# A change to a kernel

A Trainium2 kernel in Tile for eight cores. Each change is traced through the code before it is run; then its result is given, and at the end why.

## The inputs

From the reference program:

~~~python
kernel_name = 'mk_decoder_preln_d1_seqx_r4_672255'
~~~

The reference program's inputs, by name, type and shape, before any split over the cores:

~~~text
x: bfloat16 [32, 112, 256]
ctx_1024: bfloat16 [32, 375, 256]
L0_attn_W_qkv: bfloat16 [256, 768]
L0_attn_W_out: bfloat16 [256, 256]
L0_xattn_Wq: bfloat16 [256, 256]
L0_xattn_Wkv: bfloat16 [256, 512]
L0_xattn_Wo: bfloat16 [256, 256]
L0_xattn_rel_bias: bfloat16 [32, 16]
L0_ffn_router_w: bfloat16 [8, 256]
L0_ffn_gate_w: bfloat16 [8, 256, 512]
L0_ffn_gate_b: bfloat16 [8, 512]
L0_ffn_up_w: bfloat16 [8, 256, 512]
L0_ffn_up_b: bfloat16 [8, 512]
L0_ffn_down_w: bfloat16 [8, 512, 256]
L0_ffn_down_b: bfloat16 [8, 256]
~~~

## The kernel

This version passes the check below. Lines that stand in the diff are not repeated here, as marked.

~~~python
import numpy as np
import ml_dtypes
import concourse.bass as bass
from concourse import mybir
BF = mybir.dt.bfloat16
F32 = mybir.dt.float32
AF = mybir.ActivationFunctionType
OP = mybir.AluOpType
AX = mybir.AxisListType
PSUM = bass.MemoryType.PSUM
B, S, D, KC, H = 4, 112, 256, 375, 16
T = B * S
CH = [(0, 128), (128, 128), (256, 119)]
RUNS = [[15, 0], [14, 21], [13, 48], [12, 66], [11, 80], [10, 89], [9, 96], [8, 100], [7, 104], [6, 105], [5, 106],
        [4, 107], [3, 108], [2, 109], [1, 110], [0, 111], [17, 112], [18, 113], [19, 114], [20, 115], [21, 116],
        [22, 117], [23, 118], [24, 119], [25, 123], [26, 127], [27, 134], [28, 143], [29, 157], [30, 175], [31, 202]]
NF = 512
ORDER = [8 * g + 2 * r + p for r in range(4) for g in range(2) for p in range(2)]
def input_shard_spec():
    sh = (("core_a", "core_b", "hbm"), None, None)
    return {"x": sh, "ctx_1024": sh}
def _table(parts):
    off, o = {}, 0
    for n, a in parts.items():
        off[n] = (o, a.shape[1])
        o += a.shape[1]
    return np.concatenate(list(parts.values()), 1).astype(ml_dtypes.bfloat16), off
def _consts():
    c = {}
    c["ident"] = np.eye(128, dtype=np.float32)
    j = np.zeros((128, 112), np.float32)
    j[np.arange(112), 111 - np.arange(112)] = 1
    c["rev"] = j
    pm = np.zeros((128, 512), np.float32)
    col = np.arange(256)
    pm[:, :256] = (col // 16) % 2 == 0
    pm[:, 256:] = (col // 16) % 2 == 1
# ... lines 38 to 44 stand in the diff
        i1 = RUNS[n + 1][1] if n + 1 < len(RUNS) else NF
        oh[bk, i0:i1] = 1
    d["oh"] = oh
    sel = np.zeros((32, 8 * 128), np.float32)
    for e in range(8):
        sel[e, e * 128:(e + 1) * 128] = 1
    d["sel"] = sel
    return _table(c), _table(d)
def kernel(tc, ins, outs):
    nc = tc.nc
    (cb_np, off), (db_np, off2) = _consts()
    cdram = nc.inline_tensor(cb_np, name="cbtab")
    ddram = nc.inline_tensor(db_np, name="dbtab")
    fscr = nc.dram_tensor("fscr", [H, NF], BF)
    x, ctx = ins["x"], ins["ctx_1024"]
    V, A, G, PE = nc.vector, nc.scalar, nc.gpsimd, nc.tensor
    with tc.tile_pool(name="per", bufs=1) as per, tc.tile_pool(name="wk", bufs=2) as wk:
        x_sb = per.tile([S, B, D], BF, name="x_sb")
        nc.sync.dma_start(out=x_sb[:], in_=x.rearrange("b s d -> s b d"))
        relb = per.tile([32, H], BF, name="relb")
        nc.scalar.dma_start(out=relb[:], in_=ins["L0_xattn_rel_bias"][:, :])
        cb2 = per.tile([32, db_np.shape[1]], BF, name="cb2")
        nc.scalar.dma_start(out=cb2[:], in_=ddram[:, :])
        cb = per.tile([128, cb_np.shape[1]], BF, name="cb")
        nc.sync.dma_start(out=cb[:], in_=cdram[:, :])
        wqkv = per.tile([128, 2, 768], BF, name="wqkv")
        nc.scalar.dma_start(out=wqkv[:], in_=ins["L0_attn_W_qkv"].rearrange("(k p) n -> p k n", p=128))
        A.preload_act_table_set("natural_log_exp_and_others")
        ctx_sb = per.tile([128, 12, D], BF, name="ctx_sb")
        cf = ctx.rearrange("b k d -> (b k) d")
        nc.sync.dma_start(out=ctx_sb[:, 0:4, :], in_=cf[0:512, :].rearrange("(c p) d -> p c d", p=128))
        wkv = per.tile([128, 2, 512], BF, name="wkv")
        nc.sync.dma_start(out=wkv[:], in_=ins["L0_xattn_Wkv"].rearrange("(k p) n -> p k n", p=128))
        w256 = {}
        for n in ["L0_xattn_Wq", "L0_attn_W_out", "L0_xattn_Wo"]:
            w256[n] = per.tile([128, 2, 256], BF, name=n)
            nc.sync.dma_start(out=w256[n][:], in_=ins[n].rearrange("(k p) n -> p k n", p=128))
        nc.sync.dma_start(out=ctx_sb[:, 4:8, :], in_=cf[512:1024, :].rearrange("(c p) d -> p c d", p=128))
        nc.sync.dma_start(out=ctx_sb[:, 8:11, :], in_=cf[1024:1408, :].rearrange("(c p) d -> p c d", p=128))
        nc.sync.dma_start(out=ctx_sb[:92, 11, :], in_=cf[1408:1500, :])
        rw = per.tile([8, D], BF, name="rw")
        nc.sync.dma_start(out=rw[:], in_=ins["L0_ffn_router_w"][:, :])
        gbr = per.tile([64, 128], BF, name="gbr")
        nc.sync.dma_start(out=gbr[:32, :], in_=ins["L0_ffn_gate_b"].rearrange("e (c p) -> (e c) p", p=128))
        nc.sync.dma_start(out=gbr[32:, :], in_=ins["L0_ffn_up_b"].rearrange("e (c p) -> (e c) p", p=128))
        db = per.tile([8, D], BF, name="db")
        nc.sync.dma_start(out=db[:], in_=ins["L0_ffn_down_b"][:, :])
        wg = per.tile([128, 8, 2, 512], BF, name="wg")
        wu = per.tile([128, 8, 2, 512], BF, name="wu")
        wd = per.tile([128, 8, 4, 256], BF, name="wd")
        for e in range(8):
            nc.sync.dma_start(out=wg[:, e], in_=ins["L0_ffn_gate_w"][e].rearrange("(k p) f -> p k f", p=128))
            nc.sync.dma_start(out=wu[:, e], in_=ins["L0_ffn_up_w"][e].rearrange("(k p) f -> p k f", p=128))
            nc.sync.dma_start(out=wd[:, e], in_=ins["L0_ffn_down_w"][e].rearrange("(k p) f -> p k f", p=128))
        def C(n, p=128):
            o, w = off[n]
            return cb[:p, o:o + w]
        def C2(n, p=32):
            o, w = off2[n]
            return cb2[:p, o:o + w]
        ident, rev, cm0 = C("ident"), C("rev", 112), C("cmask", S)
        eps = per.tile([128, 1], F32, name="eps")
        V.memset(eps[:], 1e-5)
        identf = per.tile([112, 112], F32, name="identf")
        va = per.tile([S, B, H, 17], BF, name="va")
        vx = per.tile([128, B, 3, H, 17], BF, name="vx")
        ctxT = per.tile([128, 2, 1536], BF, name="ctxT")
        kxT = per.tile([128, 2, 1536], BF, name="kxT")
# ... lines 113 to 119 stand in the diff
        pcount = [0]
        EBm = per.tile([128, 3, H, S], BF, name="EBm")
        x2 = per.tile([S, B, D], F32, name="x2")
        x3 = per.tile([S, B, D], F32, name="x3")
        wqm = per.tile([128, 2, 2, 256], BF, name="wqm")
        wxm = per.tile([128, 2, 2, 256], BF, name="wxm")
        q2 = per.tile([128, 2, B, 2, S], BF, name="q2")
        kT = per.tile([128, 2, T], BF, name="kT")
        xnT = per.tile([128, 2, T], BF, name="xnT")
        xn3T = per.tile([128, 2, T], BF, name="xn3T")
        rwT = per.tile([128, 2, 8], F32, name="rwT")
        gub = per.tile([128, 64], F32, name="gub")
# ... lines 132 to 190 stand in the diff
                    i = 4 * i4 + j
                    n = 128 if i < 11 else 92
# ... lines 193 to 283 stand in the diff
                m8 = wk.tile([S, 8], F32, name="m8")
# ... lines 285 to 368 stand in the diff
                    cc.remote_dma_broadcast_einops(every[:], y_sb[:].rearrange("p b d -> p (b d)"), remote_sem=recv, repeat="R p f -> S p R f")
                    cc.wait_inc(recv, 16, acquire=[every[:]])
                if nb == 2:
                    for r in range(8):
# ... lines 373 to 376 stand in the diff
~~~

## The check

Each version is built for the chip and then run in the instruction-level simulator with its race detector on. The run must end, and the outputs must be finite and agree with the reference within bounds. A version can fail by a data race, a semaphore race, a deadlock, NaN or inf, wrong values, a read of memory that it has not written, or a refusal by the build. The simulator fills memory that was never written with NaN and refuses most reads of bytes that still belong to an earlier tile. Tile gives a tile its slot at its first write; tiles of one tag take their slots in the order in which the code first writes them, while other ready work may be reordered; a deadlock over slots is found when the kernel is built. The race detector takes semaphore waits and drains, with what follows from them, as order. Queue order serves between TensorE's matmuls and transposes, except in the row-tile case below; on another engine it does not order a compute instruction's write after an earlier compute instruction's read, whatever the distance. It also counts as data races, when nothing orders them, two engines on one PSUM bank and 32-partition quadrant, reads included; two matmuls from different row tiles of one tiling mode into one bank and quadrant; and two Pool instructions in which different Q7 cores both read or both write the same 16 partitions, the cores being counted from each operand's start partition. A wait on an engine's compute instruction covers its earlier compute instructions. Most reads of SBUF or PSUM bytes last written under another tensor's name are refused, padding included.

## Change 1, to the kernel above

~~~diff
--- before.py
+++ after.py
@@ -38,7 +38,7 @@
     c["pm"] = pm
     k = np.arange(128)[:, None]
     q = np.arange(112)[None, :]
-    c["cmask"] = ((k <= q) & (k > q - 64)).astype(np.float32)
+    c["cmask"] = np.tile(np.where((k <= q) & (k > q - 64), 0.0, -1e30), (1, 4)).astype(np.float32)
     d = {}
     oh = np.zeros((32, NF), np.float32)
     for n, (bk, i0) in enumerate(RUNS):
@@ -113,7 +113,7 @@
         G.memset(va[:, :, :, 16:17], 1.0)
         G.memset(vx[:, :, :, :, 16:17], 1.0)
         G.memset(ctxT[:, :, 1500:], 0.0)
-        NP = 5
+        NP = 6
         Pbuf = [per.tile([128, H * S + 16], BF, name=f"P{i}") for i in range(NP)]
         for p in Pbuf:
             G.memset(p[:, H * S:], 0.0)
@@ -132,59 +132,75 @@
         gates = per.tile([S, B, 8], F32, name="gates")
         gT = per.tile([8, T + 16], BF, name="gT")
         G.memset(gT[:, T:], 0.0)
-        for par in range(2):
-            for wm, src in ((wqm, wqkv[:, :, 0:256]),):
-                G.tensor_tensor(out=wm[:, par], in0=src, in1=C("pm")[:, 256 * par:256 * par + 256].unsqueeze(1).to_broadcast([128, 2, 256]), op=OP.mult)
-        def lnorm(src, dst, tagp, eng):
-            st = wk.tile([S, 6], F32, name="st" + tagp)
-            mv = wk.tile([S, 2], F32, name="mv" + tagp)
-            rs = wk.tile([S, 1], F32, name="rs" + tagp)
-            V.bn_stats(out=st[:], in_=src)
-            V.bn_aggr(out=mv[:], in_=st[:])
-            A.activation(out=rs[:], in_=mv[:, 1:2], func=AF.Ln, bias=eps[:S, :], scale=1.0)
-            A.activation(out=rs[:], in_=rs[:], func=AF.Exp, scale=-0.5)
-            eng.tensor_scalar(out=dst, in0=src, scalar1=mv[:, 0:1], scalar2=rs[:, 0:1], op0=OP.subtract, op1=OP.mult)
+        def newton_rsqrt(dst, var, tag, n):
+            vv = wk.tile([S, n], F32, name="nv" + tag)
+            t1 = wk.tile([S, n], F32, name="nt" + tag)
+            I32 = mybir.dt.int32
+            V.tensor_scalar(out=vv[:], in0=var, scalar1=1e-5, scalar2=None, op0=OP.add)
+            V.tensor_scalar(out=t1[:].bitcast(I32), in0=vv[:].bitcast(I32), scalar1=1, scalar2=None, op0=OP.logical_shift_right)
+            V.tensor_scalar(out=dst.bitcast(I32), in0=t1[:].bitcast(I32), scalar1=-1, scalar2=0x5F3759DF, op0=OP.mult, op1=OP.add)
+            for _ in range(3):
+                V.tensor_tensor(out=t1[:], in0=dst, in1=dst, op=OP.mult)
+                V.scalar_tensor_tensor(out=t1[:], in0=t1[:], scalar=-0.5, in1=vv[:], op0=OP.mult, op1=OP.mult)
+                V.scalar_tensor_tensor(out=dst, in0=t1[:], scalar=1.5, in1=dst, op0=OP.add, op1=OP.mult)
+        E = mybir.EngineType
         with tc.tile_pool(name="pS", bufs=2, space=PSUM) as pS, tc.tile_pool(name="pM", bufs=2, space=PSUM) as pM, \
-                tc.tile_pool(name="pO", bufs=2, space=PSUM) as pO:
+                tc.tile_pool(name="pO", bufs=2, space=PSUM) as pO, \
+                tc.manual_schedule(engines={E.PE, E.Activation, E.DVE}):
             def misc(shape, dt):
                 return pM.tile(shape, dt, name="misc")
-            ft = misc([H, NF], F32)
+            evi = [0]
+            def evac(out, in_, eng=None):
+                if eng is None:
+                    eng = "AV"[evi[0] % 2]
+                    evi[0] += 1
+                (A.copy if eng == "A" else V.tensor_copy)(out=out, in_=in_)
+            st1 = per.tile([S, B, 6], F32, name="st1")
+            mv1 = per.tile([S, B, 2], F32, name="mv1")
+            rs1 = per.tile([S, B], F32, name="rs1")
+            for b in range(B):
+                V.bn_stats(out=st1[:, b], in_=x_sb[:, b])
+            for b in range(B):
+                V.bn_aggr(out=mv1[:, b], in_=st1[:, b])
+            A.activation(out=rs1[:], in_=mv1[:, :, 1], func=AF.Ln, bias=eps[:S, :], scale=1.0)
+            A.activation(out=rs1[:], in_=rs1[:], func=AF.Exp, scale=-0.5)
             relp = per.tile([32, 4, 2, 2], BF, name="relp")
             V.tensor_copy(out=relp[:], in_=relb[:].rearrange("b (g r p) -> b r g p", g=2, r=4, p=2))
-            PE.matmul(ft[:], lhsT=relp[:].rearrange("b r g p -> b (r g p)"), rhs=C2("oh"), start=True, stop=True)
-            fsb = per.tile([H, NF], BF, name="fsb")
-            A.activation(out=fsb[:], in_=ft[:], func=AF.Exp)
-            G.dma_start(out=fscr[:, :], in_=fsb[:])
-            for c, (o, n) in enumerate(CH):
-                G.dma_start(out=EBm[:n, c], in_=bass.AP(tensor=fscr, offset=o, ap=[[1, n], [NF, H], [1, S]]))
-            def transp(src, dst, perm):
-                tp = misc([128, 2, S], BF)
-                for k in range(2):
-                    PE.transpose(tp[:, k, :], src[:, 128 * k:128 * k + 128], perm)
-                V.tensor_copy(out=dst, in_=tp[:])
-            for b in range(B):
-                xn = wk.tile([S, D], BF, name="xn")
-                lnorm(x_sb[:, b], xn[:], "1", V)
-                transp(xn, xnT[:, :, b * S:(b + 1) * S], ident[:S, :S])
-            for g in range(2):
-                for par in range(2):
-                    ps = misc([128, 512], F32)
+            for par in range(2):
+                V.tensor_tensor(out=wqm[:, par], in0=wqkv[:, :, 0:256],
+                                in1=C("pm")[:, 256 * par:256 * par + 256].unsqueeze(1).to_broadcast([128, 2, 256]), op=OP.mult)
+                G.tensor_tensor(out=wxm[:, par], in0=w256["L0_xattn_Wq"][:],
+                                in1=C("pm")[:, 256 * par:256 * par + 256].unsqueeze(1).to_broadcast([128, 2, 256]), op=OP.mult)
+            for bb in range(2):
+                tp = misc([128, 2, 2, S], BF)
+                for i in range(2):
+                    b = 2 * bb + i
+                    xn = wk.tile([S, D], BF, name="xn")
+                    V.tensor_scalar(out=xn[:], in0=x_sb[:, b], scalar1=mv1[:, b, 0:1], scalar2=rs1[:, b:b + 1], op0=OP.subtract, op1=OP.mult)
                     for k in range(2):
-                        PE.matmul(ps[:, :T], lhsT=wqm[:, par, k, 128 * g:128 * g + 128], rhs=xnT[:, k, :], start=k == 0, stop=k == 1)
-                    (A.copy if par else V.tensor_copy)(out=q2[:, g, :, par, :], in_=ps[:, :T].rearrange("p (b s) -> p b s", b=B))
+                        PE.transpose(tp[:, k, i, :], xn[:, 128 * k:128 * k + 128], ident[:S, :S])
+                evac(xnT[:, :, 2 * bb * S:2 * (bb + 1) * S], tp[:].rearrange("p k i s -> p k (i s)"))
+            def qkv_q(g, par):
                 ps = misc([128, 512], F32)
                 for k in range(2):
+                    PE.matmul(ps[:, :T], lhsT=wqm[:, par, k, 128 * g:128 * g + 128], rhs=xnT[:, k, :], start=k == 0, stop=k == 1)
+                evac(q2[:, g, :, par, :], ps[:, :T].rearrange("p (b s) -> p b s", b=B))
+            def qkv_k(g):
+                ps = misc([128, 512], F32)
+                for k in range(2):
                     PE.matmul(ps[:, :T], lhsT=wqkv[:, k, 256 + 128 * g:384 + 128 * g], rhs=xnT[:, k, :], start=k == 0, stop=k == 1)
-                (A.copy if g else V.tensor_copy)(out=kT[:, g, :], in_=ps[:, :T])
-            for bb in range(2):
+                evac(kT[:, g, :], ps[:, :T])
+            def qkv_v(bb):
                 ps = misc([S, 2, D], F32)
                 for i in range(2):
                     b = 2 * bb + i
                     for k in range(2):
                         PE.matmul(ps[:, i], lhsT=xnT[:, k, b * S:(b + 1) * S], rhs=wqkv[:, k, 512:], start=k == 0, stop=k == 1)
-                (A.copy if bb else V.tensor_copy)(out=va[:, 2 * bb:2 * bb + 2, :, 0:16], in_=ps[:].rearrange("p i (h d) -> p i h d", h=H))
-            for par in range(2):
-                G.tensor_tensor(out=wxm[:, par], in0=w256["L0_xattn_Wq"][:], in1=C("pm")[:, 256 * par:256 * par + 256].unsqueeze(1).to_broadcast([128, 2, 256]), op=OP.mult)
+                evac(va[:, 2 * bb:2 * bb + 2, :, 0:16], ps[:].rearrange("p i (h d) -> p i h d", h=H))
+            for g in range(2):
+                for par in range(2):
+                    qkv_q(g, par)
+                qkv_k(g)
             def ctx_tr(i4):
                 tp = misc([128, 2, 4, 128], BF)
                 for j in range(4):
@@ -193,91 +209,123 @@
                     for k in range(2):
                         PE.transpose(tp[:, k, j, :n], ctx_sb[:n, i, 128 * k:128 * k + 128], ident[:n, :n])
                 w = 512 if i4 < 2 else 476
-                A.copy(out=ctxT[:, :, 512 * i4:512 * i4 + w], in_=tp[:].rearrange("p k j s -> p k (j s)")[:, :, :w])
-            def ctx_k(i):
+                evac(ctxT[:, :, 512 * i4:512 * i4 + w], tp[:].rearrange("p k j s -> p k (j s)")[:, :, :w], "V")
+            def ctx_k(i, g):
                 o = 512 * i
-                n = 512
-                for g in range(2):
-                    ps = misc([128, 512], F32)
+                ps = misc([128, 512], F32)
+                for k in range(2):
+                    PE.matmul(ps[:], lhsT=wkv[:, k, 128 * g:128 * g + 128], rhs=ctxT[:, k, o:o + 512], start=k == 0, stop=k == 1)
+                evac(kxT[:, g, o:o + 512], ps[:], "A")
+            vxf = vx[:].rearrange("p b c h d -> p (b c) h d")
+            def ctx_v(j):
+                ps = misc([128, 2, D], F32)
+                for ii in range(2):
+                    b, c = divmod(2 * j + ii, 3)
+                    o = b * KC + CH[c][0]
                     for k in range(2):
-                        PE.matmul(ps[:, :n], lhsT=wkv[:, k, 128 * g:128 * g + 128], rhs=ctxT[:, k, o:o + n], start=k == 0, stop=k == 1)
-                    (A.copy if g else V.tensor_copy)(out=kxT[:, g, o:o + n], in_=ps[:, :n])
-            def ctx_v(b):
-                for cs in ((0, 1), (2,)):
-                    ps = misc([128, 2, D], F32)
-                    for ii, c in enumerate(cs):
-                        o = CH[c][0]
-                        for k in range(2):
-                            PE.matmul(ps[:, ii], lhsT=ctxT[:, k, b * KC + o:b * KC + o + 128], rhs=wkv[:, k, 256:], start=k == 0, stop=k == 1)
-                    A.copy(out=vx[:, b, cs[0]:cs[-1] + 1, :, 0:16], in_=ps[:, :len(cs)].rearrange("p i (h d) -> p i h d", h=H))
-            def attend(chunks, scale, mul, On):
-                O = pO.tile([128, H, 17], F32, name="O")
-                nch = len(chunks)
-                for ci, (n, kt, qmk, vv) in enumerate(chunks):
-                    P = Pbuf[pcount[0] % NP]
-                    pcount[0] += 1
-                    for t in range(2):
-                        Sp = pS.tile([128, 2, 512], F32, name="Sp")
-                        for g in range(2):
-                            for rr in range(2):
-                                r = 2 * t + rr
-                                PE.matmul(Sp[:n, rr, 224 * g:224 * g + 224], lhsT=kt(g, r), rhs=qmk(g, r), start=True, stop=True)
-                        A.activation(out=P[:n, t * 896:(t + 1) * 896].rearrange("p (a c) -> p a c", a=2),
-                                     in_=Sp[:n, :, :448], func=AF.Exp, scale=scale)
-                    m, eng = mul(ci, n)
-                    eng.tensor_tensor(out=P[:n, :H * S].rearrange("p (h s) -> p h s", h=H),
-                                      in0=P[:n, :H * S].rearrange("p (h s) -> p h s", h=H), in1=m, op=OP.mult)
-                    for pos in range(H):
-                        h = ORDER[pos]
-                        PE.matmul(O[:, h, :], lhsT=P[:n, pos * S:pos * S + 128], rhs=vv(h), start=ci == 0 and pos == 0,
-                                  stop=ci == nch - 1, skip_group_check=True)
+                        PE.matmul(ps[:, ii], lhsT=ctxT[:, k, o:o + 128], rhs=wkv[:, k, 256:], start=k == 0, stop=k == 1)
+                evac(vxf[:, 2 * j:2 * j + 2, :, 0:16], ps[:].rearrange("p i (h d) -> p i h d", h=H), "A")
+            def ctx_gen():
+                for i in range(3):
+                    ctx_tr(i)
+                    yield
+                    for g in range(2):
+                        ctx_k(i, g)
+                        yield
+                    for j in ((0,), (1, 2), (3, 4, 5))[i]:
+                        ctx_v(j)
+                        yield
+            def bias_gen():
+                ft = misc([H, NF], F32)
+                PE.matmul(ft[:], lhsT=relp[:].rearrange("b r g p -> b (r g p)"), rhs=C2("oh"), start=True, stop=True)
+                fsb = per.tile([H, NF], BF, name="fsb")
+                A.activation(out=fsb[:], in_=ft[:], func=AF.Exp)
+                G.dma_start(out=fscr[:, :], in_=fsb[:])
+                for c, (o, n) in enumerate(CH):
+                    G.dma_start(out=EBm[:n, c], in_=bass.AP(tensor=fscr, offset=o, ap=[[1, n], [NF, H], [1, S]]))
+                yield
+                V.tensor_copy(out=identf[:], in_=ident[:112, :112])
+                tb = misc([128, 2, 8], BF)
+                for k in range(2):
+                    PE.transpose(tb[:, k, :], rw[:, 128 * k:128 * k + 128], ident[:8, :8])
+                V.tensor_copy(out=rwT[:], in_=tb[:])
+                yield
+                tb = misc([128, 64], BF)
+                PE.transpose(tb[:], gbr[:], ident[:64, :64])
+                V.tensor_copy(out=gub[:], in_=tb[:])
+                yield
+            def transp(src, dst, perm, eng):
+                tp = misc([128, 2, S], BF)
+                for k in range(2):
+                    PE.transpose(tp[:, k, :], src[:, 128 * k:128 * k + 128], perm)
+                evac(dst, tp[:], eng)
+            def normalise(O):
+                On = wk.tile([S, D], BF, name="On")
                 rc = wk.tile([S, H], F32, name="rc")
                 V.reciprocal(out=rc[:], in_=O[:S, :, 16])
                 V.tensor_tensor(out=On[:].rearrange("p (h d) -> p h d", h=H), in0=O[:S, :, 0:16],
                                 in1=rc[:].unsqueeze(2).to_broadcast([S, H, 16]), op=OP.mult)
-            def outproj(On, perm, w, res, dst):
-                OT = wk.tile([128, 2, S], BF, name="OT")
-                transp(On, OT[:], perm)
+                return On
+            def outproj(OT, w, res, dst):
                 ps = misc([S, D], F32)
                 for k in range(2):
                     PE.matmul(ps[:], lhsT=OT[:, k, :], rhs=w256[w][:, k, :], start=k == 0, stop=k == 1)
                 V.tensor_tensor(out=dst, in0=ps[:], in1=res, op=OP.add)
-            def selfattn(b):
-                On = wk.tile([S, D], BF, name="On")
-                attend([(S, lambda g, r: kT[32 * r:32 * r + 32, g, b * S:(b + 1) * S],
-                         lambda g, r: q2[32 * r:32 * r + 32, g, b].rearrange("p j s -> p (j s)"),
-                         lambda h: va[:, b, h, :])], 0.25,
-                       lambda ci, n: (cm0.unsqueeze(1).to_broadcast([S, H, S]), G if b else V), On)
-                outproj(On, ident[:S, :S], "L0_attn_W_out", x_sb[:, b], x2[:, b])
-            def xattn(b):
+            def stats(src, tag):
+                st = wk.tile([S, 6], F32, name="st" + tag)
+                mv = wk.tile([S, 2], F32, name="mv" + tag)
+                V.bn_stats(out=st[:], in_=src)
+                V.bn_aggr(out=mv[:], in_=st[:])
+                return mv
+            qxs = {}
+            def chain_S(b, O):
+                On = normalise(O)
+                yield
+                OT = wk.tile([128, 2, S], BF, name="OT")
+                transp(On, OT[:], ident[:S, :S], "V")
+                yield
+                outproj(OT, "L0_attn_W_out", x_sb[:, b], x2[:, b])
+                mv = stats(x2[:, b], "2")
+                rs = wk.tile([S, 1], F32, name="rs2")
+                A.activation(out=rs[:], in_=mv[:, 1:2], func=AF.Ln, bias=eps[:S, :], scale=1.0)
+                A.activation(out=rs[:], in_=rs[:], func=AF.Exp, scale=-0.5)
+                yield
                 xn = wk.tile([S, D], BF, name="xn")
-                lnorm(x2[:, b], xn[:], "2", V)
+                V.tensor_scalar(out=xn[:], in0=x2[:, b], scalar1=mv[:, 0:1], scalar2=rs[:, 0:1], op0=OP.subtract, op1=OP.mult)
+                yield
                 xnT2 = wk.tile([128, 2, S], BF, name="xnT2")
-                transp(xn, xnT2[:], rev)
-                qx = wk.tile([128, 2, 2, S], BF, name="qx")
+                transp(xn, xnT2[:], rev, "V")
+                yield
+                qx = per.tile([128, 2, 2, S], BF, name=f"qx{b}")
                 ps = misc([128, 2, 2, S], F32)
                 for g in range(2):
                     for par in range(2):
                         for k in range(2):
                             PE.matmul(ps[:, g, par], lhsT=wxm[:, par, k, 128 * g:128 * g + 128], rhs=xnT2[:, k, :], start=k == 0, stop=k == 1)
-                V.tensor_copy(out=qx[:], in_=ps[:])
-                On = wk.tile([S, D], BF, name="On")
-                def mk(ci, o, n):
-                    return (n, lambda g, r: kxT[32 * r:32 * r + 32, g, b * KC + o:b * KC + o + n],
-                            lambda g, r: qx[32 * r:32 * r + 32, g].rearrange("p j s -> p (j s)"),
-                            lambda h: vx[:n, b, ci, h, :])
-                attend([mk(ci, o, n) for ci, (o, n) in enumerate(CH)], 1.0,
-                       lambda ci, n: (EBm[:n, ci], V), On)
-                outproj(On, rev, "L0_xattn_Wo", x2[:, b], x3[:, b])
-            def route(b):
+                evac(qx[:], ps[:], "V")
+                qxs[b] = qx
+                yield
+            def chain_X(b, O):
+                On = normalise(O)
+                yield
+                OT = wk.tile([128, 2, S], BF, name="OT")
+                transp(On, OT[:], rev, "V")
+                yield
+                outproj(OT, "L0_xattn_Wo", x2[:, b], x3[:, b])
+                mv = stats(x3[:, b], "3")
+                yield
+                rs = wk.tile([S, 1], F32, name="rs3")
+                newton_rsqrt(rs[:], mv[:, 1:2], "3", 1)
                 xf = wk.tile([S, D], F32, name="xf")
-                lnorm(x3[:, b], xf[:], "3", G)
+                V.tensor_scalar(out=xf[:], in0=x3[:, b], scalar1=mv[:, 0:1], scalar2=rs[:, 0:1], op0=OP.subtract, op1=OP.mult)
+                yield
                 tp = misc([128, 2, S], F32)
                 for k in range(2):
                     PE.transpose(tp[:, k, :], xf[:, 128 * k:128 * k + 128], identf[:])
                 xfT = wk.tile([128, 2, S], F32, name="xfT")
-                V.tensor_copy(out=xfT[:], in_=tp[:])
+                evac(xfT[:], tp[:], "A")
                 G.tensor_copy(out=xn3T[:, :, b * S:(b + 1) * S], in_=xfT[:])
+                yield
                 lg = misc([S, 8], F32)
                 for k in range(2):
                     PE.matmul(lg[:], lhsT=xfT[:, k, :], rhs=rwT[:, k, :], start=k == 0, stop=k == 1)
@@ -285,84 +333,191 @@
                 V.max(out=m8[:], in_=lg[:])
                 lgs = wk.tile([S, 8], F32, name="lgs")
                 V.tensor_scalar(out=lgs[:], in0=lg[:], scalar1=m8[:, 0:1], scalar2=None, op0=OP.subtract)
+                mk = wk.tile([S, 8], F32, name="mk")
+                V.tensor_scalar(out=mk[:], in0=lg[:], scalar1=m8[:, 1:2], scalar2=None, op0=OP.is_ge)
                 ex = wk.tile([S, 8], F32, name="ex")
                 zs = wk.tile([S, 1], F32, name="zs")
-                A.activation(out=ex[:], in_=lgs[:], func=AF.Exp, accum_out=zs[:])
+                if b < 2:
+                    A.activation(out=ex[:], in_=lgs[:], func=AF.Exp, accum_out=zs[:])
+                    yield
+                else:
+                    th = wk.tile([S, 8], F32, name="th")
+                    dn = wk.tile([S, 8], F32, name="dn")
+                    A.activation(out=th[:], in_=lgs[:], func=AF.Tanh, scale=0.5)
+                    yield
+                    V.tensor_scalar(out=dn[:], in0=th[:], scalar1=-1.0, scalar2=1.0, op0=OP.mult, op1=OP.add)
+                    V.reciprocal(out=dn[:], in_=dn[:])
+                    V.scalar_tensor_tensor(out=ex[:], in0=th[:], scalar=1.0, in1=dn[:], op0=OP.add, op1=OP.mult)
+                    V.tensor_reduce(out=zs[:], in_=ex[:], axis=AX.X, op=OP.add)
                 em = wk.tile([S, 8], F32, name="em")
-                V.scalar_tensor_tensor(out=em[:], in0=lg[:], scalar=m8[:, 1:2], in1=ex[:], op0=OP.is_ge, op1=OP.mult)
+                V.tensor_tensor(out=em[:], in0=mk[:], in1=ex[:], op=OP.mult)
                 sm = wk.tile([S, 1], F32, name="sm")
                 V.tensor_reduce(out=sm[:], in_=em[:], axis=AX.X, op=OP.add)
                 V.scalar_tensor_tensor(out=sm[:], in0=zs[:], scalar=1e-9, in1=sm[:], op0=OP.mult, op1=OP.add)
                 V.reciprocal(out=sm[:], in_=sm[:])
                 V.tensor_scalar(out=gates[:, b], in0=em[:], scalar1=sm[:, 0:1], scalar2=None, op0=OP.mult)
+                yield
                 gp = misc([8, S], F32)
                 PE.transpose(gp[:], gates[:, b], identf[:])
                 V.tensor_copy(out=gT[:, b * S:(b + 1) * S], in_=gp[:])
-            def prep():
-                V.tensor_copy(out=identf[:], in_=ident[:112, :112])
-                tb = misc([128, 2, 8], BF)
-                for k in range(2):
-                    PE.transpose(tb[:, k, :], rw[:, 128 * k:128 * k + 128], ident[:8, :8])
-                V.tensor_copy(out=rwT[:], in_=tb[:])
-                tb = misc([128, 64], BF)
-                PE.transpose(tb[:], gbr[:], ident[:64, :64])
-                V.tensor_copy(out=gub[:], in_=tb[:])
-            selfattn(0)
-            ctx_tr(0)
-            ctx_k(0)
-            ctx_v(0)
-            selfattn(1)
-            xattn(0)
-            ctx_tr(1)
-            ctx_k(1)
-            ctx_v(1)
-            selfattn(2)
-            xattn(1)
-            prep()
-            route(0)
-            ctx_tr(2)
-            ctx_k(2)
-            ctx_v(2)
-            selfattn(3)
-            xattn(2)
-            route(1)
-            ctx_v(3)
-            xattn(3)
-            route(2)
-            route(3)
-        with tc.tile_pool(name="pY", bufs=1, space=PSUM) as pY, tc.tile_pool(name="pG", bufs=2, space=PSUM) as pG:
-            o = outs[0].rearrange("(r b) s d -> s r b d", r=8)
-            pbs = per.tile([128, 8, T], BF, name="pbs")
-            for e in range(8):
-                pb = pG.tile([128, 512], F32, name="pb")
-                PE.matmul(pb[:, :T], lhsT=C2("sel", 8)[:, e * 128:(e + 1) * 128], rhs=gT[:, :T], start=True, stop=True)
-                (A.copy if e % 2 else V.tensor_copy)(out=pbs[:, e], in_=pb[:, :T])
-            for (b0, nb) in ((0, 2), (2, 1), (3, 1)):
+                yield
+            units = [("S", b, 0) for b in range(B)] + [("X", b, c) for b in range(B) for c in range(3)]
+            POOLC = 0
+            Ps, Os, Sps = {}, {}, {}
+            def score(hs):
+                kind, b, c = units[hs // 2]
+                t = hs % 2
+                Sp = pS.tile([128, 2, 512], F32, name="Sp")
+                Sps[hs] = Sp
+                n = S if kind == "S" else CH[c][1]
+                if kind == "S":
+                    for rr in range(2):
+                        PE.matmul(Sp[:, rr, :448], lhsT=ident[:S, :], rhs=cm0, start=True, stop=False, skip_group_check=True)
+                for g in range(2):
+                    for rr in range(2):
+                        r = 2 * t + rr
+                        if kind == "S":
+                            kk = kT[32 * r:32 * r + 32, g, b * S:(b + 1) * S]
+                            qq = q2[32 * r:32 * r + 32, g, b]
+                        else:
+                            o = b * KC + CH[c][0]
+                            kk = kxT[32 * r:32 * r + 32, g, o:o + n]
+                            qq = qxs[b][32 * r:32 * r + 32, g]
+                        PE.matmul(Sp[:n, rr, 224 * g:224 * g + 224], lhsT=kk, rhs=qq.rearrange("p j s -> p (j s)"),
+                                  start=kind == "X", stop=True, skip_group_check=True)
+            def expo(hs):
+                kind, b, c = units[hs // 2]
+                t = hs % 2
+                n = S if kind == "S" else CH[c][1]
+                if t == 0:
+                    Ps[hs // 2] = Pbuf[pcount[0] % NP]
+                    pcount[0] += 1
+                P = Ps[hs // 2]
+                A.activation(out=P[:n, t * 896:(t + 1) * 896].rearrange("p (a c) -> p a c", a=2),
+                             in_=Sps[hs][:n, :, :448], func=AF.Exp, scale=0.25 if kind == "S" else 1.0)
+            def mult(hs):
+                kind, b, c = units[hs // 2]
+                if kind == "S":
+                    return
+                t = hs % 2
+                n = CH[c][1]
+                P = Ps[hs // 2]
+                (G if c == POOLC else V).tensor_tensor(out=P[:n, t * 896:(t + 1) * 896].rearrange("p (h s) -> p h s", h=8),
+                                                       in0=P[:n, t * 896:(t + 1) * 896].rearrange("p (h s) -> p h s", h=8),
+                                                       in1=EBm[:n, c, 8 * t:8 * t + 8], op=OP.mult)
+            avn = {}
+            def av(hs):
+                kind, b, c = units[hs // 2]
+                t = hs % 2
+                key = (kind, b)
+                if key not in Os:
+                    Os[key] = pO.tile([128, H, 17], F32, name="O")
+                    avn[key] = 0
+                tot = 2 if kind == "S" else 6
+                O, P = Os[key], Ps[hs // 2]
+                n = S if kind == "S" else CH[c][1]
+                for pos in range(8 * t, 8 * t + 8):
+                    h = ORDER[pos]
+                    vv = va[:, b, h, :] if kind == "S" else vx[:n, b, c, h, :]
+                    PE.matmul(O[:, h, :], lhsT=P[:n, pos * S:pos * S + 128], rhs=vv, start=avn[key] == 0 and pos == 8 * t,
+                              stop=avn[key] == tot - 1, skip_group_check=True)
+                avn[key] += 1
+                if avn[key] == tot:
+                    chains.append(chain_S(b, O) if kind == "S" else chain_X(b, O))
+                    owner[id(chains[-1])] = key
+            chains, owner = [], {}
+            done = set()
+            def advance(lst, k=99):
+                for gen in list(lst)[:k]:
+                    try:
+                        next(gen)
+                    except StopIteration:
+                        lst.remove(gen)
+                        done.add(owner.get(id(gen)))
+            bg = [bias_gen()]
+            qkv_v(0)
+            cx = [ctx_gen()]
+            vdone = [False]
+            pend_mult, pend_av = [], []
+            NH = 2 * len(units)
+            score(0)
+            hs = 0
+            step = 0
+            scored = 1
+            while hs < NH or pend_av or pend_mult:
+                assert step < 200
+                while scored <= hs + 1 and scored < NH:
+                    kind, b, c = units[scored // 2]
+                    if not (kind == "S" or ("S", b) in done):
+                        break
+                    score(scored)
+                    scored += 1
+                did = None
+                if hs < scored and hs < NH:
+                    expo(hs)
+                    did = hs
+                    hs += 1
+                for h2 in pend_mult:
+                    mult(h2)
+                    k2 = units[h2 // 2]
+                    pend_av.append((step + (5 if k2[0] == "X" and k2[2] == POOLC else 1), h2))
+                pend_mult = [did] if did is not None else []
+                for it in [p for p in pend_av if p[0] <= step]:
+                    pend_av.remove(it)
+                    av(it[1])
+                advance(chains)
+                if step == 0:
+                    qkv_v(1)
+                else:
+                    advance(cx, 1)
+                    advance(bg, 1)
+                step += 1
+            xchains = list(chains)
+            def moe_group(b0, nb, side):
                 t0, n = b0 * S, nb * S
-                Y = pY.tile([128, nb, D], F32, name=f"Y{b0 % 2}")
+                pbs = wk.tile([128, 8, 224], BF, name="pbs")
+                for e in range(8):
+                    pb = misc([128, 512], F32)
+                    PE.matmul(pb[:, :n], lhsT=C2("sel", 8)[:, e * 128:(e + 1) * 128], rhs=gT[:, t0:t0 + n], start=True, stop=True)
+                    evac(pbs[:, e, :n], pb[:, :n])
+                Y = pO.tile([128, nb, D], F32, name="O")
                 for i in range(nb):
                     PE.matmul(Y[:, i, :], lhsT=gT[:, (b0 + i) * S:(b0 + i) * S + 128], rhs=db[:], start=i == 0, stop=False, skip_group_check=True)
+                hbuf = {}
+                def down(e):
+                    h = hbuf.pop(e)
+                    for i in range(nb):
+                        for f in range(4):
+                            PE.matmul(Y[:, i, :], lhsT=h[:, f, i * S:i * S + 128], rhs=wd[:, e, f, :], start=False,
+                                      stop=e == 7 and f == 3, skip_group_check=True)
                 for e in range(8):
                     h = wk.tile([128, 4, 224 + 16], BF, name="h", bufs=3)
                     sl = wk.tile([128, 4, n], BF, name="sl")
                     G.memset(h[:, :, n:n + 16], 0.0)
-                    for f in range(4):
-                        gp = pG.tile([128, 512], F32, name="gp")
-                        up = pG.tile([128, 512], F32, name="up")
-                        for k in range(2):
-                            PE.matmul(gp[:, :n], lhsT=wg[:, e, k, 128 * f:128 * f + 128], rhs=xn3T[:, k, t0:t0 + n], start=k == 0, stop=k == 1)
-                        for k in range(2):
-                            PE.matmul(up[:, :n], lhsT=wu[:, e, k, 128 * f:128 * f + 128], rhs=xn3T[:, k, t0:t0 + n], start=k == 0, stop=k == 1)
-                        A.activation(out=sl[:, f, :], in_=gp[:, :n], func=AF.Silu, bias=gub[:, 4 * e + f:4 * e + f + 1])
-                        V.scalar_tensor_tensor(out=h[:, f, :n], in0=up[:, :n], scalar=gub[:, 32 + 4 * e + f:33 + 4 * e + f],
-                                               in1=sl[:, f, :], op0=OP.add, op1=OP.mult)
-                    V.tensor_tensor(out=h[:, :, :n], in0=h[:, :, :n], in1=pbs[:, e, t0:t0 + n].unsqueeze(1).to_broadcast([128, 4, n]), op=OP.mult)
-                    for i in range(nb):
-                        for f in range(4):
-                            PE.matmul(Y[:, i, :], lhsT=h[:, f, i * S:i * S + 128], rhs=wd[:, e, f, :], start=False,
-                                      stop=e == 7 and f == 3, skip_group_check=True)
+                    for ff in range(2):
+                        gu = pS.tile([128, 2, 512], F32, name="Sp")
+                        for f2 in range(2):
+                            f = 2 * ff + f2
+                            for j, w in enumerate((wg, wu)):
+                                for k in range(2):
+                                    PE.matmul(gu[:, f2, j * n:(j + 1) * n], lhsT=w[:, e, k, 128 * f:128 * f + 128], rhs=xn3T[:, k, t0:t0 + n],
+                                              start=k == 0, stop=k == 1)
+                        for f2 in range(2):
+                            f = 2 * ff + f2
+                            A.activation(out=sl[:, f, :], in_=gu[:, f2, 0:n], func=AF.Silu, bias=gub[:, 4 * e + f:4 * e + f + 1])
+                            V.scalar_tensor_tensor(out=h[:, f, :n], in0=gu[:, f2, n:2 * n], scalar=gub[:, 32 + 4 * e + f:33 + 4 * e + f],
+                                                   in1=sl[:, f, :], op0=OP.add, op1=OP.mult)
+                        advance(side)
+                    V.tensor_tensor(out=h[:, :, :n], in0=h[:, :, :n], in1=pbs[:, e, :n].unsqueeze(1).to_broadcast([128, 4, n]), op=OP.mult)
+                    hbuf[e] = h
+                    if e:
+                        down(e - 1)
+                down(7)
                 y_sb = per.tile([S, nb, D], BF, name=f"y{b0}")
                 V.tensor_tensor(out=y_sb[:], in0=Y[:S], in1=x3[:, b0:b0 + nb], op=OP.add)
+                send(b0, nb, y_sb)
+            o = outs[0].rearrange("(r b) s d -> s r b d", r=8)
+            def send(b0, nb, y_sb):
                 every = per.tile([S, 8, nb * D], BF, name=f"every{b0}")
                 with tc.collective(replica_groups=[list(range(8))], shared_outs=[every[:]], sems=1) as cc:
                     (recv,) = cc.sems
@@ -373,4 +528,11 @@
                         nc.sync.dma_start(out=o[:, r, b0:b0 + nb, :], in_=every[:, r].rearrange("p (b d) -> p b d", b=nb))
                 else:
                     for q in range(2):
-                        (nc.scalar if q else nc.sync).dma_start(out=o[:, 4 * q:4 * q + 4, b0, :], in_=every[:, 4 * q:4 * q + 4])
+                        nc.sync.dma_start(out=o[:, 4 * q:4 * q + 4, b0, :], in_=every[:, 4 * q:4 * q + 4])
+            while not (("X", 0) in done and ("X", 1) in done):
+                advance(xchains)
+            moe_group(0, 2, xchains)
+            while xchains:
+                advance(xchains)
+            moe_group(2, 1, [])
+            moe_group(3, 1, [])
~~~

### Trace

1. The diff, hunk by hunk.
- `cmask` becomes an additive 0 / -1e30 table, tiled to 448 columns; `cb` grows by 672 bytes.
- `NP` goes from 5 to 6: one more P buffer of 3,616 bytes.
- The tail is rewritten under `manual_schedule` for PE, Activation and DVE. This brings in `newton_rsqrt`, `evac`, batched layernorm 1, QKV helpers, and generators for context and bias.
- Attention is split into half units: `score`, `expo`, `mult`, `av`, with `chain_S` and `chain_X` as generators that advance once per step.
- The router becomes part of `chain_X`; for b of 2 and 3 it uses Tanh in place of Exp.
- MoE becomes `moe_group`, using the tags `misc`, `O` and `Sp`, and advancing the remaining chains inside its loop. `pbs` is now built per group.
- Output DMAs of the last two groups move to sync.

2. Mask. `PE.matmul(Sp[:, rr, :448], lhsT=ident[:S, :], rhs=cm0, start=True, stop=False` contracts 112 partitions into 448 columns and sets their bits on all four quadrants. The scores follow with `start=kind == "X"`, False for S, so they add. The Trainium skill's PSUM page states that a matmul without the first flag adds where the bit is set. Columns are (g, par, s), four blocks of 112, which the tile by 4 matches. Exp of 0.25 × -1e30 is 0, finite. Do different row tiles share a bank? Bank `rr` takes only r = 2t+rr for both g; the mask matmul uses the full row mode. On slot reuse, ACT's read stands between. Closed.

3. PSUM space: pS is 2 × 2 banks, pM 2, pO 2, so 8. Y with nb=2 is 2 × 256 × 4 = 2,048 bytes, one bank. The largest misc tiles, [128,2,4,128] bf16 and [128,512] F32, are 2,048 bytes. Fits. SBUF: the tables, weights and buffers add up to roughly 195,000 bytes against about 212,992 usable, not near the limit.

4. Step loop by hand. Before it, `score(0)`. Step 0: `score(1)`, `expo(0)`. Step 1: `expo(1)`, `mult(0)` schedules av at 2. Step 2: `av(0)`. Step 3: `av(1)` completes S0 and `advance(chains)` runs normalise. Hence chain_S(b) starts at 2b+3. It has six yields, so the seventh `next` ends it at 2b+9: S0 at 9, S1 at 11, S2 at 13, S3 at 15.
At step 7 the score of hs 8 breaks because S0 is not done; steps 8 and 9 issue no expo. Step 10 scores 8 and 9 and runs `expo(8)`. From there expo(hs) is at step hs+2, and no later unit is held.

5. Does `av` of half 0 read unwritten columns of P? pos 7 reads columns 784 to 911, sixteen of them in half 1. Both halves pass the same gate, so expo(2u+1) is one step after expo(2u), and av(2u) comes at least two steps after. Written first. pos 15 ends at 1808, inside the zeroed pad. Does P rotate too early? X0 c=0 is unit 4, with last av at step 17; unit 10 takes that buffer at step 22. Closed.

6. O slots. X0's av calls are at 14 to 17: c=1 first, c=0 at 16 and 17 by the delay of 5. The start flag follows `avn[key] == 0`, so the first issued matmul clears the bank whatever chunk it belongs to. The X chains begin at 17, 23, 29, 35, each with normalise in that same step. At most two O tiles are open. The wk tiles of a chain live about a step, and chains start at least two steps apart, so two slots suffice under the fixed order. The misc tiles are all read before the yield (`mk` takes over the late read of `lg`). No slot cycle is seen.

7. Context order. One cx piece per step from step 1: `ctx_tr(0)` 1, keys 2 and 3, `ctx_v(0)` 4, `ctx_tr(1)` 5, `ctx_tr(2)` 10, last `ctx_v(5)` 15. X0 scores at step 10 need kxT below 375, written at step 3. X1 needs up to 750, written by step 7. `ctx_v(5)` reads to column 1509, and the columns from 1500 are memset. EBm is loaded at step 1, used at step 11. Closed.

8. Where do the chains stand when the loop ends? Half 31: expo at 33, mult at 34, av at 35. X3 completes at 35 and normalises then. The loop ends after step 35.
X2 begins at 29: normalise 29, transp 30, outproj 31, newton 32, transpose of xf 33, logits and Tanh 34, gates 35. Its next piece, `V.tensor_copy(out=gT[:, b * S:(b + 1) * S], in_=gp[:])`, belongs to the following advance.
X1 began at 23 and ended at 31. So `while not (("X", 0) in done and ("X", 1) in done)` runs no trip.

9. Who has written what `moe_group(0, 2, xchains)` reads? The `pbs` matmuls read gT[:, 0:224], written by X0 and X1. Then for i=1: `lhsT=gT[:, (b0 + i) * S:(b0 + i) * S + 128]` is gT[:, 112:240]. Columns 224 to 239 belong to b=2. Does any other line fill them? The only memset is `G.memset(gT[:, T:], 0.0)`, columns 448 to 463. The b=2 copy is emitted at the first `advance(side)`, inside e=0, after this matmul in program order. No later write can serve an earlier read; Tile would instead order the write after it. gT is a `per` tile, so those bytes are simply unwritten. The old code ran all four routes before MoE, so the overhang was always filled.

10. Do the extra columns matter? They feed only output partitions 112 to 127 of Y, and `Y[:S]` drops them, so the values in the output would survive. The read itself is of 16 columns never written, which the check names as a failure. Group (2,1) reads columns up to 351, but `advance(side)` in the first group has finished X3 by then; group (3,1) ends in the memset pad.

11. Remaining places. xn3T for groups 0 and 1 is written by step 27 at the latest. h's pad n to n+16 is memset for each e, and three buffers cover the lag of `down`. `newton_rsqrt` rounds its seed, which three iterations repair. (1+tanh)/(1-tanh) has a denominator of at least 1, since the shifted logits are not positive. `send` and `o` are defined before the first call.

12. Weighing: the read of gT[:, 224:240] precedes its writer in program order on every schedule, one chain step too early. NaN on the way would be another face of the same read. No deadlock, race or build refusal was found ahead of it. Forecast: the check should stop on a read of never-written memory, at the down-bias matmul of the first MoE group.

Verdict before the run: it reads memory that it has not written, or goes out of bounds (chance of passing: 6 in 100).

### Result

The version read memory that it had not written, or went out of bounds.

~~~text
concourse.bass_interp.WorkerFailure: Worker process crashed during simulation: 1 (exit code 1), 2 (exit code 1), 3 (exit code 1), 4 (exit code 1), 5 (exit code 1), 6 (exit code 1), 7 (exit code 1), 8 (exit code 1)
Worker 1 raised RuntimeError: Attempt to read data for sbuf tensor gT_192 (id: 46) accessed memory that's partially uninitialized
(The other workers' errors are in this exception's `raised`, and on stderr.)
~~~

## Trying a fix

Steps 9 and 10 found this fault. The message's partially uninitialized `gT` is the source of the down-bias matmul's 112:240 slice, whose columns 224 to 239 have no writer yet; 192 and 46 only label the tensor. Memsetting all of `gT` once supplies them and keeps the overlap.

~~~diff
--- before.py
+++ after.py
@@ -132,5 +132,5 @@
         gates = per.tile([S, B, 8], F32, name="gates")
         gT = per.tile([8, T + 16], BF, name="gT")
-        G.memset(gT[:, T:], 0.0)
+        G.memset(gT[:], 0.0)
         def newton_rsqrt(dst, var, tag, n):
             vv = wk.tile([S, n], F32, name="nv" + tag)
~~~

Every column of `gT` now holds zero or a gate before any matmul reads it, and the 16 early columns reach only output partitions that `Y[:S]` drops. Tile orders the later gate copies after both memset and matmul. No space is added. P, `h` and `ctxT` overhangs are already covered. The remaining risk is a fault in the interleaved MoE tail or the Tanh and Newton values that the stop hid. Chance of passing: 79 in 100.

The patched version passed the check.

The pass confirms that no other fault of the version stops this check. The patched version was not run on a chip. The patch quiets the check: the first MoE group still reads columns 224 to 239 of `gT` before their gates exist, now as zeros, and the printed code drops those results. The chains stay interleaved with the MoE loop; each batch's one gate copy now also follows the memset. No other printed place needs the same mend.

## Why change 1 failed

The deciding rule, from the check's text, is that a read of never-written memory can fail, whether or not the values are used later.

The kernel before the change had the same 16-column overhang. There `route(2)` and `route(3)` stood before the MoE block, so the columns were filled.

The full memset satisfies the check rather than correcting a value. By the printed code a chip's output would not change (not run), so only the checker objects.

The trace in hindsight. The forecast was right. Step 8 placed X2 at its gates when the loop ends, and step 9 decided the case by following the i=1 slice past the columns of batch 1. Recounted: the X chains start at 17, 23, 29 and 35, X1 ends at 31, the loop ends after 35, and the slices of the later groups end at columns 351 and 463. Steps 8, 9 and 10 hold and decide the case. The patched version also settles the doubts in steps 2, 3 and 6 on the mask accumulation, space and slot cycles as far as the check goes, since it changes none of those lines.

To carry over. When a change starts a consumer before all producers have finished, recompute the full width of each padded slice, here 128 columns for 112 rows of data, and ask who has written the overhang by then.
